# A change to a kernel

A Trainium2 kernel in Tile for eight cores. Each change is traced through the code before it is run; then its result is given, and at the end why.

## The inputs

From the reference program:

~~~python
kernel_name = 'mk_seq_postln_d1_jaxref_r4_f3a9bd'
~~~

The reference program's inputs, by name, type and shape, before any split over the cores:

~~~text
L0_attn_x: bfloat16 [8, 512, 256]
L0_attn_Wqkv: bfloat16 [256, 768]
L0_attn_Wo: bfloat16 [256, 256]
L0_ffn_norm_weight: bfloat16 [256]
L0_ffn_router_w: bfloat16 [8, 256]
L0_ffn_sw1: bfloat16 [256, 1024]
L0_ffn_sb1: bfloat16 [1024]
L0_ffn_sw2: bfloat16 [1024, 256]
L0_ffn_sb2: bfloat16 [256]
L0_ffn_ew1: bfloat16 [8, 256, 1024]
L0_ffn_eb1: bfloat16 [8, 1024]
L0_ffn_ew2: bfloat16 [8, 1024, 256]
L0_ffn_eb2: bfloat16 [8, 256]
~~~

## The kernel

This version passes the check below. Parts that the changes do not touch are left out, as marked.

~~~python
from contextlib import ExitStack
import numpy as np
from concourse import mybir
import concourse.bass as bass
BF = mybir.dt.bfloat16
F32 = mybir.dt.float32
U32 = mybir.dt.uint32
AF = mybir.ActivationFunctionType
OP = mybir.AluOpType
AX = mybir.AxisListType
QK_MAX = 272.0
C = 96
def input_shard_spec():
    return {"L0_attn_x": (("core_a", "core_b", "hbm"), None, None)}
def _consts():
    p = np.arange(128)
    cb = np.zeros((128, 128 * 3 + C + 32), np.float32)
    cb[:, 0:128] = np.eye(128)
    cb[:, 128:256] = p[:, None] < p[None, :]
    cb[:, 256:384] = 1.0
    cb[:, 384:384 + C] = np.arange(1, C + 1)[None]
    cb[:, 384 + C - 1] = -1.0
# ... lines 23 to 29 left out
    tab = np.concatenate([np.tile(cos, (8, 1)), np.tile(sin, (8, 1))], 1)
# ... lines 31 to 48 left out
def kernel(tc, ins, outs):
# ... lines 50 to 56 left out
    with (
        tc.tile_pool(name="w", bufs=1) as wp,
        tc.tile_pool(name="s", bufs=2) as sp,
    ):
        x_sb = wp.tile([128, 4, 256], BF, name="x_sb")
        nc.sync.dma_start(out=x_sb[:], in_=x[0].rearrange("(a p) d -> p a d", p=128))
        cb = wp.tile([128, 384 + C + 32], BF, name="cb")
        nc.scalar.dma_start(out=cb[:, 0:128], in_=cb_d[:, 0:128])
        wqkv = wp.tile([128, 2, 768], BF, name="wqkv")
# ... lines 66 to 68 left out
        tab = wp.tile([128, 2, 512], BF, name="tab")
        nc.scalar.dma_start(out=tab[:], in_=tab_d[:].rearrange("p (c n) -> p c n", c=2))
        nc.sync.dma_start(out=wqkv[:, :, 512:768], in_=wsrc[:, :, 512:768])
        cf = wp.tile([128, 203], F32, name="cf")
        nc.sync.dma_start(out=cf[:], in_=cf_d[:])
        nc.sync.dma_start(out=cb[:, 128:], in_=cb_d[:, 128:])
        R = wp.tile([128, 128], BF, name="R")
# ... lines 76 to 80 left out
        wo = wp.tile([128, 2, 256], BF, name="wo")
        nc.sync.dma_start(out=wo[:], in_=ins["L0_attn_Wo"].rearrange("(c p) n -> p c n", p=128))
        sw1 = wp.tile([128, 2, 1024], BF, name="sw1")
        nc.sync.dma_start(out=sw1[:], in_=ins["L0_ffn_sw1"].rearrange("(c p) n -> p c n", p=128))
        w1a = wp.tile([128, 8, 2, 1024], BF, name="w1a")
        w2a = wp.tile([128, 8, 8, 256], BF, name="w2a")
        w1 = [w1a[:, e] for e in range(8)]
        w2 = [w2a[:, e] for e in range(8)]
        for e in range(8):
            nc.sync.dma_start(out=w1[e], in_=ins["L0_ffn_ew1"][e].rearrange("(c p) n -> p c n", p=128))
            nc.sync.dma_start(out=w2[e], in_=ins["L0_ffn_ew2"][e].rearrange("(c p) n -> p c n", p=128))
        yb = wp.tile([128, 2, 256], BF, name="yb")
# ... lines 93 to 95 left out
        sbb = wp.tile([128, 256], BF, name="sbb")
        nc.sync.dma_start(out=sbb[:], in_=ins["L0_ffn_sb2"].rearrange("(o n) -> o n", o=1).to_broadcast([128, 256]))
        sw2 = wp.tile([128, 8, 256], BF, name="sw2")
# ... lines 99 to 108 left out
        V, A, P, T = nc.vector, nc.scalar, nc.gpsimd, nc.tensor
        clk = dict(P=12.6, A=9.0, D=9.2, G=9.4)
        ev = {}
        INF = 1e9
        def rdy(keys):
            return max([ev.get(k, INF) if isinstance(k, (str, tuple)) else k for k in keys] + [0.0])
        def run(e, cost, dep=0.0, key=None):
            s = max(clk[e], dep)
            clk[e] = s + cost
            if key is not None:
                ev[key] = clk[e] + 0.1
            return clk[e] + 0.1
        TICK = 3.41333
        tick = {2: 2000, 3: 4000}
        def rate():
            k = int(clk["P"] / TICK)
            if tick.get(k - 1, 0) < 3060:
                return 0.000833
            return 0.000513 if tick.get(k - 2, 0) >= 3060 else 0.000417
        def count(c, n):
            clk["P"] += c
            k = int(clk["P"] / TICK)
            tick[k] = tick.get(k, 0) + n
        def mm(out, lhsT, rhs, start=True, stop=True, n=None, par=1, w=1.0, lo=0.027):
            T.matmul(out, lhsT=lhsT, rhs=rhs, start=start, stop=stop)
            n = n or rhs.free_size()
            count(max(lo, n * rate() / par + 0.001), n * w)
        def tp(out, in_, idn, k=1):
            T.transpose(out, in_, idn)
            count(k * (128 * rate() + 0.001), 128)
        def pend():
            return clk["P"] + 0.2
        def pick(ca, cd, dep):
            ta = max(clk["A"], dep) + ca + (0.8 if nS < 32 else 0)
            td = max(clk["D"], dep) + cd
            return "A" if ta <= td else "D"
        pools = {}
        def S_tile(dt=F32):
            return pools["S"].tile([128, 2, 512 if dt == F32 else 1024], dt, name="S", tag="S", bufs=2)
        ring = [("m", 0), ("m", 1), ("m", 2)]
        ph = dict(m=0, b=None)
        bfree = {k: 0.0 for k in ring}
        def bank_ready(k=0):
            return bfree[ring[(ph["m"] + k) % len(ring)]]
        def bank(dt=F32):
            ph["b"] = ring[ph["m"] % len(ring)]
            ph["m"] += 1
            t = ph["b"][0]
            return pools[t].tile([128, 512 if dt == F32 else 1024], dt, name=t, tag=t, bufs=3 if t == "m" else 4)
        def release(t, b=None):
            bfree[b or ph["b"]] = t + 0.1
        def all_banks():
            stack["S"].close()
            stack["n"] = ExitStack()
            pools["n"] = stack["n"].enter_context(tc.tile_pool(name="psn", bufs=1, space=bass.MemoryType.PSUM))
            i = ph["m"] % 3
            o = [ring[(i + j) % 3] for j in range(3)]
            n = [("n", j) for j in range(4)]
            for k in n:
                bfree[k] = clk["A"] + 0.1
            st_[1]["hs"] = sp.tile([128, 4, 512], BF, name="hs1", tag="big", bufs=1)[:].rearrange("p a (b c) -> p (a b) c", c=256)
            ring[:] = [o[0], o[1], o[2], n[0], n[1], n[2], n[3]]
            ph["m"] = 0
        stack = {}
        nS = 0
        def evac(kind, out, in_, n, sc=None, key=None, eng=None):
            d = pend()
            ca, cd = n / 1200 + 0.06, n / 960 + 0.07
            e = eng or pick(ca, cd, d)
            if e == "A":
                if sc is None:
                    A.copy(out, in_)
                else:
                    A.activation(out, in_, AF.Copy, scale=sc)
            elif sc is None:
                V.tensor_copy(out, in_)
            else:
                V.tensor_scalar(out=out, in0=in_, scalar1=sc, scalar2=None, op0=OP.mult)
            return run(e, ca if e == "A" else cd, d, key)
        ET = mybir.EngineType
        with tc.manual_schedule(engines={ET.PE, ET.Activation, ET.DVE, ET.Pool}):
            for k in ("m", "O", "S"):
                stack[k] = ExitStack()
                pools[k] = stack[k].enter_context(tc.tile_pool(name="ps" + k, bufs=1, space=bass.MemoryType.PSUM))
            wz = wp.tile([128, 512], BF, name="wz")
# ... lines 194 to 197 left out
            va = wp.tile([128, 4, 16, 17], BF, name="va")
            vaf = va[:].rearrange("p a h f -> p (a h f)")
            P.memset(va[:, :, :, 16:17], 1.0)
            def dummy():
                b = bank()
                mm(b[:, 0:512], wz[:, 0:128], wz[:])
                release(clk["P"] - 0.1)
            xr = wp.tile([128, 4, 256], F32, name="xr")
            P.tensor_copy(xr[:], x_sb[:])
            xT = wp.tile([128, 2, 512], BF, name="xT")
            for c in range(2):
                pt = bank(BF)
                for a in range(4):
                    tp(pt[:, a * 128:(a + 1) * 128], x_sb[:, a, c * 128:(c + 1) * 128], ident)
                release(evac("x", xT[:, c, :], pt[:, 0:512], 512, eng="AD"[1 - c]))
            wr = sp.tile([128, 6, 256], BF, name="ysb", tag="ysb")[:].rearrange("p a b -> p (a b)")[:, 0:1024].rearrange("p (c n) -> p c n", c=2)
            src = wqkv[:, :, 0:512].rearrange("p c (h s f) -> p c h s f", s=2, f=8)
# ... lines 215 to 224 left out
            kTa = wp.tile([128, 2, 512], BF, name="kTa")
            kT = [kTa[:, g] for g in range(2)]
            q4a = wp.tile([128, 8, 512], BF, name="q4a")
            q4f = q4a[:].rearrange("p a n -> p (a n)")
            q4 = [[q4a[:, g * 4 + j] for j in range(4)] for g in range(2)]
            def rope(dstt, pa, raw, lo, n):
                t1 = sp.tile([128, 512], BF, name="t1", tag="t1", bufs=2)
                t2 = sp.tile([128, 512], BF, name="t2", tag="t2", bufs=2)
                V.tensor_tensor(out=t1[:, :n], in0=pa, in1=tab[:, 0, lo:lo + n], op=OP.mult)
                V.tensor_tensor(out=t2[:, :n], in0=raw, in1=tab[:, 1, lo:lo + n], op=OP.mult)
                yield
                V.tensor_tensor(out=dstt, in0=t1[:, :n], in1=t2[:, :n], op=OP.add)
                yield
            def proj(pairs, off, lo, n):
                for c in range(2):
                    for o, w in pairs:
                        mm(o, w[:, c, off:off + 128], xT[:, c, lo:lo + n], start=c == 0, stop=c == 1)
            def kproj(g):
# ... lines 243 to 246 left out
                raw = sp.tile([128, 512], BF, name="raw", tag="raw", bufs=2)
# ... lines 248 to 254 left out
            def qmask(g, lo, n):
                for j in range(4):
                    V.tensor_scalar(out=q4[g][j][:, lo:lo + n], in0=qr[g][:, lo:lo + n], scalar1=cf[:, 191 + j:192 + j], scalar2=None, op0=OP.mult)
            kTz = sp.tile([128, 4, 512], BF, name="kTz", tag="big", bufs=1)
            P.memset(kTz[:], 0.0)
            def kzero(g):
                for b in range(2):
                    r = slice(b * 64, (b + 1) * 64)
                    P.tensor_copy(kTz[r, 2 * g + b, :], kTa[r, g, :])
                    run("G", 0.6, rdy([f"k{g}"]), f"kz{g}")
            qra = wp.tile([128, 2, 512], BF, name="qra")
# ... lines 266 to 283 left out
            def qrest(g):
# ... lines 285 to 288 left out
                raw = sp.tile([128, 512], BF, name="raw", tag="raw", bufs=2)
# ... lines 290 to 298 left out
            def vproj():
                for a2 in range(2):
                    yield ["bank", 15.5]
                    pv = bank()
                    for j in range(2):
                        a = a2 * 2 + j
                        for c in range(2):
                            mm(pv[:, j * 256:(j + 1) * 256], xT[:, c, a * 128:(a + 1) * 128], wqkv[:, c, 512:768], start=c == 0, stop=c == 1)
                    release(evac("v", va[:, a2 * 2:a2 * 2 + 2, :, 0:16], pv[:].rearrange("p (a h f) -> p a h f", f=16, a=2), 512, key="va", eng="D"))
                    if a2 == 0:
                        ev.pop("va")
            Rt = wp.tile([128, 90], F32, name="Rt")
            ngb = wp.tile([128, 64], BF, name="ngb")
            rw = wp.tile([128, 2, 8], F32, name="rw")
# ... lines 313 to 316 left out
            meanf = wp.tile([128, 128], F32, name="meanf")
# ... lines 318 to 333 left out
            on = [wp.tile([128, 256], BF, name=f"on{q}") for q in range(4)]
            PAIRS = [(g, j) for g in range(2) for j in range(4)]
            Ot = {}
            pts = {}
            def emit_S(n, full=False):
# ... lines 339 to 348 left out
                if not full:
                    clk["P"] += 0.1
                pt = sp.tile([128, 2, 512], BF, name="pt", tag="pt", bufs=6)
                A.activation(pt[:].rearrange("p a b -> p (a b)"), st[:].rearrange("p a b -> p (a b)"), AF.Exp, scale=0.25)
                t = run("A", 0.905, pend(), f"x{n}")
                pts[n] = pt
            def emit_AV(n):
                pt = pts.pop(n)
                q, (g, j) = n // 8, PAIRS[n % 8]
                if n % 8 == 0:
                    Ot[q] = pools["O"].tile([128, 16, 17], F32, name="O", tag="O", bufs=1)
                O = Ot[q]
                for b in range(2):
                    h = g * 8 + b * 4 + j
                    for kt in range(4):
                        mm(O[:, h, :], pt[:, b, kt * 128:(kt + 1) * 128], va[:, kt, h, :], start=kt == 0, stop=kt == 3)
                clk["P"] += 0.1
                if n % 8 == 7:
                    rec = sp.tile([128, 16, 1], F32, name="rec", tag="rec")
                    V.reciprocal(rec[:], O[:, :, 16:17])
                    V.tensor_tensor(out=on[q][:].rearrange("p (h f) -> p h f", f=16), in0=O[:, :, 0:16], in1=rec[:].to_broadcast([128, 16, 16]), op=OP.mult)
                    run("D", 0.63, pend(), f"on{q}")
            hs0 = wp.tile([128, 8, 256], BF, name="hs0")
            x1 = wp.tile([128, 4, 256], F32, name="x1")
            nT = wp.tile([128, 4, 2, 128], BF, name="nT")
            cmb = wp.tile([128, 4, 8], BF, name="cmb")
# ... lines 375 to 377 left out
            for hf in range(2):
                st_[hf] = dict(
                    nb=wp.tile([128, 2, 256], BF, name=f"nb{hf}"),
                    msk=wp.tile([128, 2, 8], BF, name=f"msk{hf}"), G=wp.tile([128, 2, 768], BF, name=f"G{hf}"),
                    mine=wp.tile([128, 2, 256], BF, name=f"mine{hf}"),
                )
            st_[0]["hs"] = hs0[:]
            def ln_stats(src, tag):
                st6 = sp.tile([128, 6], F32, name="st6" + tag, tag="st6" + tag)
                mv = sp.tile([128, 2], F32, name="mv" + tag, tag="mv" + tag, bufs=3)
                V.bn_stats(st6[:], src)
                V.bn_aggr(mv[:], st6[:])
                return mv
            def rsqrt(out, in_):
                P.tensor_tensor(out=out, in0=in_, in1=cf[:, 138:139], op=OP.pow)
            def norm_stats(r):
                mv = ln_stats(r[:], "a")
                ve = sp.tile([128, 2], F32, name="ve", tag="ve")
                V.tensor_scalar(out=ve[:, 0:1], in0=mv[:, 1:2], scalar1=1e-5, scalar2=None, op0=OP.add)
                V.scalar_tensor_tensor(out=ve[:, 1:2], in0=ve[:, 0:1], scalar=1e-8, in1=mv[:, 1:2], op0=OP.mult, op1=OP.add)
                rs = sp.tile([128, 2], F32, name="rs", tag="rs", bufs=3)
                rsqrt(rs[:, 1:2], ve[:, 1:2])
                rsqrt(rs[:, 0:1], ve[:, 0:1])
                return mv, rs
            def combine_weights(pb, vm, mask, out):
                den = sp.tile([128, 1], F32, name="den", tag="den")
                V.tensor_scalar(out=pb[:], in0=pb[:], scalar1=1.0, scalar2=None, op0=OP.add)
                V.reciprocal(pb[:], pb[:])
                V.max(vm[:], pb[:])
                V.scalar_tensor_tensor(out=den[:], in0=vm[:, 0:1], scalar=1e-6, in1=vm[:, 1:2], op0=OP.add, op1=OP.add)
                V.reciprocal(den[:], den[:])
                V.scalar_tensor_tensor(out=out, in0=pb[:], scalar=den[:], in1=mask, op0=OP.mult, op1=OP.mult)
            okh = wp.tile([1, 4], F32, name="okh")
            fl1 = wp.tile([1, 1], mybir.dt.int32, name="fl1")
            MAX_COUNT = C - 1.0
            ENG = (ET.PE, ET.Activation, ET.DVE, ET.Pool, ET.SP)
            def h_tile():
                return sp.tile([128, 8, C], BF, name="hT", tag="hT", bufs=8)[:].rearrange("p a b -> p (a b)")
            def guard_att():
                sq = [h_tile()[:, 0:512] for _ in range(4)]
                for i, (t, ks) in enumerate(((kT[0], ["k0"]), (kT[1], ["k1"]), (qr[0], ["q0_1"]), (qr[1], ["q1_1"]))):
                    yield ["np"] + ks
                    P.tensor_tensor(out=sq[i], in0=t, in1=t, op=OP.mult)
                    run("G", 1.15, rdy(ks), f"sq{i}")
                yield ["sq0", "sq1", "sq2", "sq3", "bank"]
                b = bank()
                for i in range(4):
                    mm(b[32 * i:32 * i + 32, :], bd32, sq[i], par=4)
                mx = sp.tile([128, 1], F32, name="mx", tag="mx")
                ok = sp.tile([128, 1], BF, name="ok", tag="ok")
                V.tensor_reduce(mx[:], b[:], axis=AX.X, op=OP.max)
                release(run("D", 0.6, pend()))
                V.tensor_scalar(out=ok[:], in0=mx[:], scalar1=QK_MAX, scalar2=None, op0=OP.is_le)
                t = run("D", 0.2)
                yield [t, "bank"]
                b = bank()
                mm(b[0:1, 0:1], ok[:], ones[:, 0:1])
                V.tensor_copy(okh[:, 2:3], b[0:1, 0:1])
                t = run("D", 0.12, pend())
                release(t)
                ev["att"] = t
            def fbank(dt=F32):
                return bank(dt)
            def guard():
                yield ["att", "fl2", "x13", "cm3", "nTb3"]
                V.tensor_reduce(okh[:, 3:4], okh[:, 0:3], axis=AX.X, op=OP.add)
                V.tensor_copy(fl1[:], okh[:, 3:4])
                yield [run("D", 0.2) + 0.5]
                with tc.If(nc.values_load(fl1[0:1, 0:1], engines=ENG, min_val=0, max_val=144) < 144):
                    redo()
                for e in clk:
                    clk[e] += 0.5
                clk["P"] += 0.5
                ev["if"] = clk["P"]
            def redo():
                ds = bass.ds
                def f2(t):
                    return t.rearrange("p a b -> p (a b)")
                kf, qf, xf, x1f = f2(kTa[:]), f2(qra[:]), f2(xr[:]), f2(x1[:])
                nTf = nT[:].rearrange("p q c n -> p (q c n)")
                w1f = w1a[:].rearrange("p e c n -> p (e c n)")
                w2f = w2a[:].rearrange("p e m n -> p (e m n)")
                half = [sp.tile([128, 2, 512], BF, name="pt", tag="pt", bufs=6) for _ in range(4)]
# ... lines 461 to 463 left out
                qz = sp.tile([128, 128], BF, name="qz", tag="qz", bufs=1)
                col = sp.tile([128, 8], F32, name="col", tag="col", bufs=1)
                cf8 = sp.tile([128, 4, 8], F32, name="cf8", tag="cf8", bufs=1)
                cb8 = sp.tile([128, 8], BF, name="cb8", tag="cb8", bufs=1)
                with tc.For_i(0, 4) as q:
                    with tc.For_i(0, 2) as g:
                        with tc.For_i(0, 8) as h:
                            nm, dn = col[:, 0:1], col[:, 1:2]
                            V.tensor_scalar(out=qz[:], in0=qf[:, ds(g * 512 + q * 128, 128)], scalar1=cf[:, ds(h + 195, 1)], scalar2=None, op0=OP.mult)
                            sc = fbank()
                            T.matmul(sc[:], lhsT=qz[:], rhs=kf[:, ds(g * 512, 512)], start=True, stop=True)
                            V.tensor_reduce(nm, sc[:], axis=AX.X, op=OP.max)
# ... lines 476 to 493 left out
                    r = sp.tile([128, 256], F32, name="r", tag="r", bufs=3)
                    V.tensor_tensor(out=r[:], in0=pw[:, 0:256], in1=xf[:, ds(q * 256, 256)], op=OP.add)
                    pt = fbank()
                    for c in range(2):
                        T.transpose(pt[:, c * 128:(c + 1) * 128], r[:, c * 128:(c + 1) * 128], identf)
                    rT = sp.tile([128, 2, 128], F32, name="rT", tag="rT")
                    V.tensor_copy(f2(rT[:]), pt[:, 0:256])
                    pl = fbank()
                    for c in range(2):
                        T.matmul(pl[:, 0:8], lhsT=rT[:, c, :], rhs=rw[:, c, :], start=c == 0, stop=c == 1)
                    mv, rs = norm_stats(r)
                    nbq = osf
                    V.tensor_scalar(out=nbq, in0=r[:], scalar1=mv[:, 0:1], scalar2=rs[:, 1:2], op0=OP.subtract, op1=OP.mult)
                    pt = fbank(BF)
                    for c in range(2):
                        T.transpose(pt[:, c * 128:(c + 1) * 128], nbq[:, c * 128:(c + 1) * 128], ident)
                        V.tensor_scalar(out=nTf[:, ds(q * 256 + c * 128, 128)], in0=pt[:, c * 128:(c + 1) * 128], scalar1=nw[:, c:c + 1], scalar2=None, op0=OP.mult)
                    vm = sp.tile([128, 8], F32, name="vm", tag="vm", bufs=3)
                    vi = sp.tile([128, 8], U32, name="vi", tag="vi")
                    lg = sp.tile([128, 8], F32, name="lg", tag="lg", bufs=3)
                    vif = sp.tile([128, 2], F32, name="vif", tag="vif")
                    m1 = sp.tile([128, 8], F32, name="m1", tag="m1")
                    pb = sp.tile([128, 8], F32, name="pb", tag="pb", bufs=3)
                    V.tensor_copy(lg[:], pl[:, 0:8])
                    V.max(vm[:], lg[:])
                    V.max_index(vi[:], vm[:], lg[:])
                    V.tensor_copy(vif[:], vi[:, 0:2])
# ... lines 521 to 527 left out
                    V.tensor_copy(cG.rearrange("p (t i s) -> p t i s", t=2, s=32)[:, :, :, 31], cb8[:].rearrange("p (t i) -> p t i", t=2))
                    pt = fbank(BF)
                    for t in range(2):
                        T.transpose(pt[:, t * 128:(t + 1) * 128], cG[:, t * 128:(t + 1) * 128], ident)
                    V.tensor_copy(cT, pt[:, 0:256])
                    b = fbank()
                    for t in range(2):
                        T.matmul(b[:, 0:256], lhsT=cT[:, t * 128:(t + 1) * 128], rhs=yb[:, t, :], start=t == 0, stop=t == 1)
# ... lines 536 to 539 left out
                with tc.For_i(0, 8) as m:
                    b = fbank()
                    for c in range(2):
                        T.matmul(b[:], lhsT=f2(sw1[:])[:, ds(m * 128 + c * 1024, 128)], rhs=nT[:, :, c, :], start=c == 0, stop=c == 1)
                    for hf in range(2):
                        A.activation(f2(st_[hf]["hs"])[:, ds(m * 256, 256)], b[:, hf * 256:(hf + 1) * 256], AF.Relu, bias=Rt[:, ds(m + 64, 1)])
                with tc.For_i(0, 8) as e:
                    with tc.For_i(0, 2) as u:
                        for m in range(4):
                            b = fbank()
                            for c in range(2):
                                T.matmul(b[:], lhsT=w1f[:, ds(e * 2048 + u * 512 + (c * 1024 + m * 128), 128)], rhs=nT[:, :, c, :], start=c == 0, stop=c == 1)
                            A.activation(half[m // 2][:, m % 2, :], b[:], AF.Relu, bias=Rt[:, ds(e * 8 + u * 4 + m, 1)])
                        for q in range(4):
                            b = fbank()
                            for m in range(4):
                                T.matmul(b[:, 0:256], lhsT=half[m // 2][:, m % 2, q * 128:(q + 1) * 128], rhs=w2f[:, ds(e * 2048 + u * 1024 + m * 256, 256)], start=m == 0, stop=m == 3)
                            V.scalar_tensor_tensor(out=x1[:, q, :], in0=b[:, 0:256], scalar=cf8[:].rearrange("p q e -> p (q e)")[:, ds(e + q * 8, 1)], in1=x1[:, q, :], op0=OP.mult, op1=OP.add)
                for t in [st_[0]["nb"], st_[1]["nb"], st_[0]["G"], st_[1]["G"], cmb] + live + [t for t, n in live_h.values() if n]:
                    P.memset(t[:], 0.0)
            def chain(q):
                hf, tt = q // 2, q % 2
                s = st_[hf]
                yield [f"on{q}", "bank"]
                onT = sp.tile([128, 2, 128], BF, name="onT", tag="onT")
                pt = bank(BF)
                for c in range(2):
                    tp(pt[:, c * 128:(c + 1) * 128], on[q][:, c * 128:(c + 1) * 128], ident)
                t = evac("o", onT[:].rearrange("p a b -> p (a b)"), pt[:, 0:256], 256)
                release(t)
                yield [t, "bank"]
                pw = bank()
                for c in range(2):
                    mm(pw[:, 0:256], onT[:, c, :], wo[:, c, :], start=c == 0, stop=c == 1)
                r = sp.tile([128, 256], F32, name="r", tag="r", bufs=3)
                V.tensor_tensor(out=r[:], in0=pw[:, 0:256], in1=xr[:, q, :], op=OP.add)
                t = run("D", 0.34, pend())
                release(t)
                yield [t, "bank"]
                pt = bank()
                for c in range(2):
                    tp(pt[:, c * 128:(c + 1) * 128], r[:, c * 128:(c + 1) * 128], identf, 2)
                rT = sp.tile([128, 2, 128], F32, name="rT", tag="rT")
                tn = evac("r", rT[:].rearrange("p a b -> p (a b)"), pt[:, 0:256], 256)
                release(tn)
                mv, rs = norm_stats(r)
                t = run("D", 1.1)
                run("G", 0.5, t, f"rs{q}")
                run("G", 0.5)
                yield [tn, "bank"]
                pl = bank()
                for c in range(2):
                    mm(pl[:, 0:8], rT[:, c, :], rw[:, c, :], start=c == 0, stop=c == 1, n=512)
                vm = sp.tile([128, 8], F32, name="vm", tag="vm", bufs=3)
                vi = sp.tile([128, 8], U32, name="vi", tag="vi")
                lg = sp.tile([128, 8], F32, name="lg", tag="lg", bufs=3)
                vif = sp.tile([128, 2], F32, name="vif", tag="vif")
                m1 = sp.tile([128, 8], F32, name="m1", tag="m1")
                V.tensor_copy(lg[:], pl[:, 0:8])
                release(run("D", 0.15, pend()))
                V.max(vm[:], lg[:])
                V.max_index(vi[:], vm[:], lg[:])
                V.tensor_copy(vif[:], vi[:, 0:2])
                V.tensor_scalar(out=m1[:], in0=iota8, scalar1=vif[:, 0:1], scalar2=None, op0=OP.is_equal)
                V.scalar_tensor_tensor(out=s["msk"][:, tt, :], in0=iota8, scalar=vif[:, 1:2], in1=m1[:], op0=OP.is_equal, op1=OP.add)
                tm = run("D", 1.1)
                yield ["np", f"rs{q}", tm - 1.0]
                V.tensor_scalar(out=s["nb"][:, tt, :], in0=r[:], scalar1=mv[:, 0:1], scalar2=rs[:, 1:2], op0=OP.subtract, op1=OP.mult)
                run("D", 0.33, ev[f"rs{q}"], f"nb{q}")
# ... lines 609 to 611 left out
                pb = sp.tile([128, 8], F32, name="pb", tag="pb", bufs=3)
                nrs = sp.tile([128, 1], F32, name="nrs", tag="nrs")
                V.tensor_scalar(out=nrs[:], in0=rs[:, 1:2], scalar1=-1.0, scalar2=None, op0=OP.mult)
                A.activation(pb[:], lg[:], AF.Exp, scale=nrs[:])
                te = run("A", 0.1, run("D", 0.1))
                yield [tm, "bank"]
                pc = bank()
                if tt:
                    mm(pc[:, 0:8], ones, s["msk"][:, 0, :], start=True, stop=False)
                mm(pc[:, 0:8], tri, s["msk"][:, tt, :], start=not tt, stop=True)
                if tt:
                    for u in range(2):
                        mm(pc[:, 8:16], ones, s["msk"][:, u, :], start=u == 0, stop=u == 1)
                pos = sp.tile([128, 8], F32, name="pos", tag="pos")
                V.scalar_tensor_tensor(out=pos[:], in0=pc[:, 0:8], scalar=1.0, in1=s["msk"][:, tt, :], op0=OP.add, op1=OP.mult)
                tpos = run("D", 0.12, pend())
                if tt:
                    okm = sp.tile([1, 8], F32, name="okm", tag="okm")
                    V.tensor_scalar(out=okm[:], in0=pc[0:1, 8:16], scalar1=MAX_COUNT, scalar2=None, op0=OP.is_le)
                    run("D", 0.08)
                release(clk["D"])
                Gv = s["G"][:, tt, 512:768].rearrange("p (e s) -> p e s", s=32)
                V.tensor_tensor(
                    out=s["G"][:, tt, 0:512].rearrange("p (e s) -> p e s", s=64),
                    in0=iota1[:, 0:64].unsqueeze(1).to_broadcast([128, 8, 64]),
                    in1=pos[:].unsqueeze(2).to_broadcast([128, 8, 64]), op=OP.is_equal)
                V.tensor_tensor(
                    out=Gv[:, :, 0:31],
                    in0=iota1[:, 64:95].unsqueeze(1).to_broadcast([128, 8, 31]),
                    in1=pos[:].unsqueeze(2).to_broadcast([128, 8, 31]), op=OP.is_equal)
                run("D", 1.05, tpos, f"G{q}")
                if tt:
                    V.tensor_reduce(okh[:, hf:hf + 1], okm[:], axis=AX.X, op=OP.add)
                    run("D", 0.1)
                    if hf:
                        ev["fl2"] = clk["D"]
                yield [f"nb{q}", "bank"]
                pt = bank(BF)
                for c in range(2):
                    tp(pt[:, c * 128:(c + 1) * 128], s["nb"][:, tt, c * 128:(c + 1) * 128], ident)
                e = pick(0.5, 0.42, pend())
                for c in range(2):
                    if e == "A":
                        A.activation(nT[:, q, c, :], pt[:, c * 128:(c + 1) * 128], AF.Copy, scale=nw[:, c:c + 1])
                    else:
                        V.tensor_scalar(out=nT[:, q, c, :], in0=pt[:, c * 128:(c + 1) * 128], scalar1=nw[:, c:c + 1], scalar2=None, op0=OP.mult)
                release(run(e, 0.5 if e == "A" else 0.42, pend(), f"nTb{q}"))
                yield ["np", te]
                combine_weights(pb, vm, s["msk"][:, tt, :], cmb[:, q, :])
                t = run("D", 1.15, te)
                P.tensor_copy(Gv[:, :, 31], cmb[:, q, :])
                run("G", 0.2, t, f"cm{q}")
            def shared(hf, lo, n, qs):
                s = st_[hf]
                per = 512 // n
                for m0 in range(0, 8, per):
                    yield [f"nTb{q}" for q in qs] + ["bank", 24.0]
                    b = bank()
                    for j in range(per):
                        for c in range(2):
                            mm(b[:, j * n:(j + 1) * n], sw1[:, c, (m0 + j) * 128:(m0 + j + 1) * 128], nT[:, qs[0]:qs[-1] + 1, c, :], start=c == 0, stop=c == 1)
                    ca, cd = per * (n / 1200 + 0.06), per * (n / 960 + 0.07)
                    e = pick(ca, cd, pend())
                    for j in range(per):
                        o, i, bi = s["hs"][:, m0 + j, lo:lo + n], b[:, j * n:(j + 1) * n], sb1T[:, m0 + j:m0 + j + 1]
                        if e == "A":
                            A.activation(o, i, AF.Relu, bias=bi)
                        else:
                            V.tensor_scalar(out=o, in0=i, scalar1=bi, scalar2=0.0, op0=OP.add, op1=OP.max)
                    release(run(e, ca if e == "A" else cd, pend(), f"hs{hf}_{lo}"))
            def moe_gather(hf):
                s = st_[hf]
                qs = (2 * hf, 2 * hf + 1)
                XT = sp.tile([128, 2, 8, C], BF, name="XT", tag="XT")
                s["XT"] = XT
                live.append(XT)
                for lo, wd, o in ((0, 64, 0), (64, 32, 512)):
                    for c in range(2):
                        yield [f"G{q}" for q in qs] + [f"nb{q}" for q in qs] + ["bank"] + ([f"cm{q}" for q in qs] if lo else [])
                        pg = bank()
                        for tt in range(2):
                            mm(pg[:, 0:8 * wd], s["nb"][:, tt, c * 128:(c + 1) * 128], s["G"][:, tt, o:o + 8 * wd], start=tt == 0, stop=tt == 1)
                        release(evac("g", XT[:, c, :, lo:lo + wd], pg[:, 0:8 * wd].rearrange("p (e s) -> p e s", s=wd), 8 * wd, nw[:, c:c + 1], key=f"XT{hf}_{lo}_{c}"))
            def moe_ffn1(hf):
                s = st_[hf]
                xk = [f"XT{hf}_{lo}_{c}" for lo in (0, 64) for c in range(2)]
                s["hT"] = {}
                for e in range(8):
                    h = sp.tile([128, 8, C], BF, name="hT", tag="hT", bufs=8)
                    for m0 in (0, 4):
                        yield xk + ["bank", 22.5 + 3.2 * e]
                        s["hT"][e] = h
                        live_h[hf, e] = [h, 2]
                        b = bank()
                        for j in range(4):
                            for c in range(2):
                                mm(b[:, j * C:(j + 1) * C], w1[e][:, c, (m0 + j) * 128:(m0 + j + 1) * 128], s["XT"][:, c, e, :], start=c == 0, stop=c == 1)
                        g = pick(0.9, 0.42, pend())
                        hv = h[:, m0:m0 + 4, C - 1:C]
                        bv = b[:, 0:4 * C].rearrange("p (m s) -> p m s", s=C)[:, :, 0:C - 1]
                        if g == "A":
                            for j in range(4):
                                A.activation(h[:, m0 + j, 0:C - 1], b[:, j * C:(j + 1) * C - 1], AF.Relu, bias=eb1T[:, e, m0 + j:m0 + j + 1])
                            P.memset(hv, 0.0)
                        else:
                            V.tensor_tensor(out=h[:, m0:m0 + 4, 0:C - 1], in0=bv, in1=ngbe[:, e, m0:m0 + 4].unsqueeze(2).to_broadcast([128, 4, C - 1]), op=OP.max)
                            P.tensor_copy(hv, eb1T[:, e, m0:m0 + 4].unsqueeze(2))
                        release(run(g, 0.9 if g == "A" else 0.47, pend(), f"h{hf}_{e}_{m0}"))
                        run("G", 0.1)
            def moe_aux(hf):
                s = st_[hf]
                qs = (2 * hf, 2 * hf + 1)
                ST = wp.tile([128, 6, 256], BF, name=f"ST{hf}")
                ws = sp.tile([128, 6], F32, name="ws", tag="ws")
                wt8 = sp.tile([128, 6, 8], F32, name="wt8", tag="wt8")
                s["ST"], s["ws"] = ST, ws
                live.extend([ST, ws])
                yield [f"G{q}" for q in qs] + [f"cm{q}" for q in qs] + ["bank"]
                pws = bank()
                for t6 in range(6):
                    for tt in range(2):
                        mm(pws[:, t6 * 8:t6 * 8 + 8], s["G"][:, tt, t6 * 128:(t6 + 1) * 128], cmb[:, 2 * hf + tt, :], start=tt == 0, stop=tt == 1)
                V.tensor_tensor(out=wt8[:].rearrange("p a b -> p (a b)"), in0=pws[:, 0:48], in1=wmask, op=OP.mult)
                release(run("D", 0.13, pend()))
                V.tensor_reduce(ws[:], wt8[:], axis=AX.X, op=OP.add)
                V.tensor_scalar(out=ws[:, 4:6], in0=ws[:, 4:6], scalar1=vcol, scalar2=None, op0=OP.add)
                run("D", 0.5, 0, f"ws{hf}")
                for lo, hi in ((0, 4), (4, 6)):
                    yield ["bank"]
                    pt = bank(BF)
                    for t6 in range(lo, hi):
                        for tt in range(2):
                            o = (t6 - lo) * 256 + tt * 128
                            tp(pt[:, o:o + 128], s["G"][:, tt, t6 * 128:(t6 + 1) * 128], ident)
                    release(evac("s", ST[:, lo:hi, :].rearrange("p a b -> p (a b)"), pt[:, 0:(hi - lo) * 256], (hi - lo) * 256, key=f"ST{hf}_{lo}"))
            def moe_ffn2(hf):
                s = st_[hf]
                ysb = sp.tile([128, 6, 256], BF, name="ysb", tag="ysb")
                s["ysb"] = ysb
                live.append(ysb)
                for t6 in (0, 1, 4, 2, 3, 5):
                    es, lo, w = ((2 * t6, 2 * t6 + 1), 0, 64) if t6 < 4 else (tuple(range(4 * (t6 - 4), 4 * (t6 - 4) + 4)), 64, 32)
                    for i, e in enumerate(es):
                        pass
                    yield [f"h{hf}_{e}_{m}" for e in es for m in (0, 4)] + [f"ws{hf}", "bank"] + [24.1 + 3.2 * e for e in es]
                    py = bank()
                    for e in es:
                        live_h[hf, e][1] -= 1
                    for m in range(8):
                        for i, e in enumerate(es):
                            mm(py[i * w:(i + 1) * w, 0:256], s["hT"][e][:, m, lo:lo + w], w2[e][:, m, :], start=m == 0, stop=m == 7, par=len(es))
                    if t6 < 4:
                        release(evac("y", ysb[:, t6, :], py[:, 0:256], 256, s["ws"][:, t6:t6 + 1], key=f"y{hf}_{t6}"))
                    else:
                        V.scalar_tensor_tensor(out=ysb[:, t6, :], in0=py[:, 0:256], scalar=s["ws"][:, t6:t6 + 1], in1=yb[:, t6 - 4, :], op0=OP.mult, op1=OP.add)
                        release(run("D", 0.34, pend(), f"y{hf}_{t6}"))
            def moe_out(hf, tt):
                s = st_[hf]
                q = 2 * hf + tt
                ks = [f"hs{hf}_{tt * 128}"] if hf == 0 else ["hs1_0"]
                yield [f"y{hf}_{t}" for t in range(6)] + ks + [f"ST{hf}_0", f"ST{hf}_4", f"x1{q}", "bank", 50.0, "if"]
                o = bank()[:, 0:256]
                bk = ph["b"]
                sl = slice(tt * 128, (tt + 1) * 128)
                for m in range(8):
                    mm(o, s["hs"][:, m, sl], sw2[:, m, :], start=m == 0, stop=False)
                for t6 in range(6):
                    mm(o, s["ST"][:, t6, sl], s["ysb"][:, t6, :], start=False, stop=t6 == 5)
                z = sp.tile([128, 256], F32, name="z", tag="z")
                V.tensor_tensor(out=z[:], in0=o, in1=x1[:, q, :], op=OP.add)
                release(run("D", 0.34, pend()), bk)
                mv = ln_stats(z[:], "z")
                rs = sp.tile([128, 1], F32, name="rz", tag="rz")
                V.tensor_scalar(out=rs[:], in0=mv[:, 1:2], scalar1=1e-5, scalar2=None, op0=OP.add)
                rsqrt(rs[:], rs[:])
                run("G", 0.5, run("D", 0.9), f"rz{q}")
                yield ["np", f"rz{q}"]
                V.tensor_scalar(out=s["mine"][:, tt, :], in0=z[:], scalar1=mv[:, 0:1], scalar2=rs[:], op0=OP.subtract, op1=OP.mult)
                run("D", 0.33, ev[f"rz{q}"], f"mine{q}")
                if tt == 1:
                    send(hf)
            def send(hf):
                s = st_[hf]
                every = [wp.tile([128, 8, 256], BF, name=f"every{hf}_{tt}") for tt in range(2)]
                with tc.collective(replica_groups=[list(range(8))], shared_outs=[e[:] for e in every], sems=2) as cc:
                    for tt in range(2):
                        cc.remote_dma_broadcast_einops(every[tt][:], s["mine"][:, tt, :], remote_sem=cc.sems[tt], repeat="R p f -> S p R f")
                    for tt in range(2):
                        cc.wait_inc(cc.sems[tt], 16, acquire=[every[tt][:]])
                        q = 2 * hf + tt
                        nc.sync.dma_start(out=outs[0][:, q * 128:(q + 1) * 128, :].rearrange("r p d -> p r d"), in_=every[tt][:])
            tasks = []
            def add(pri, gen):
                try:
                    w = next(gen)
                except StopIteration:
                    return
                tasks.append([pri, gen, w])
                tasks.sort(key=lambda t: t[0])
            def advance(t):
                try:
                    t[2] = next(t[1])
                except StopIteration:
                    tasks.remove(t)
            def wait_of(w):
                r = 0.0
                for k in w:
                    if k == "bank":
                        r = max(r, bank_ready())
                    elif k == "bank2":
                        r = max(r, bank_ready(1))
                    elif k != "np":
                        r = max(r, rdy([k]))
                return r
            nA = 0
            cnt = dict(A=0)
            clk["P"] = 14.1
            tick[4] = 3900
            for _ in qkfirst(0):
                pass
            add(1, qkfirst(1))
            add(2, vproj())
            add(3, qrest(0))
            add(4, qrest(1))
            add(5, small())
            add(6, guard_att())
            add(14, guard())
# ... lines 839 to 857 left out
            while tasks or nA < 32:
                t = clk["P"]
                hit = True
                while hit:
# ... lines 862 to 867 left out
                if nS < 32 and nS - nA < 6:
                    g = PAIRS[nS % 8][0]
                    cand.append((rdy([f"k{g}", f"q{g}_{nS // 8}", f"x{nS - 2}"]) - 0.1, "S"))
                if nA < nS:
                    w = [f"x{nA}", "va"] + ([f"on{nA // 8 - 1}"] if nA % 8 == 0 and nA else [])
                    cand.insert(0 if nS - nA >= 4 else len(cand), (rdy(w), "AV"))
                for tk in tasks:
                    if "np" not in tk[2]:
                        cand.append((wait_of(tk[2]), tk))
                nps = [wait_of(tk[2]) for tk in tasks if "np" in tk[2]]
                if not cand and not nps:
                    break
                ok = [c for c in cand if c[0] <= t + 0.03]
                if not ok:
                    tn = min([c[0] for c in cand] + nps)
                    assert tn < INF, [tk[2] for tk in tasks]
                    if tn - t > 0.15 and nA < 32 and bank_ready() <= t:
                        dummy()
# ... lines 886 to 916 left out
~~~

## The check

Each version is built for the chip and then run in the instruction-level simulator with its race detector on. The run must end, and the outputs must be finite and agree with the reference within bounds. A version can fail by a data race, a semaphore race, a deadlock, NaN or inf, wrong values, a read of memory that it has not written, or a refusal by the build. The simulator fills memory that was never written with NaN and refuses most reads of bytes that still belong to an earlier tile. Tile gives a tile its slot at its first write; tiles of one tag take their slots in the order in which the code first writes them, while other ready work may be reordered; a deadlock over slots is found when the kernel is built. The race detector takes semaphore waits and drains, with what follows from them, as order. Queue order serves between TensorE's matmuls and transposes, except in the row-tile case below; on another engine it does not order a compute instruction's write after an earlier compute instruction's read, whatever the distance. It also counts as data races, when nothing orders them, two engines on one PSUM bank and 32-partition quadrant, reads included; two matmuls from different row tiles of one tiling mode into one bank and quadrant; and two Pool instructions in which different Q7 cores both read or both write the same 16 partitions, the cores being counted from each operand's start partition. A wait on an engine's compute instruction covers its earlier compute instructions. Most reads of SBUF or PSUM bytes last written under another tensor's name are refused, padding included.

## Change 1, to the kernel above

~~~diff
--- before.py
+++ after.py
@@ -408,6 +408,7 @@
                 V.reciprocal(den[:], den[:])
                 V.scalar_tensor_tensor(out=out, in0=pb[:], scalar=den[:], in1=mask, op0=OP.mult, op1=OP.mult)
             okh = wp.tile([1, 4], F32, name="okh")
+            ncol = [wp.tile([1, 8], mybir.dt.int32, name=f"ncol{hf}") for hf in range(2)]
             fl1 = wp.tile([1, 1], mybir.dt.int32, name="fl1")
             MAX_COUNT = C - 1.0
             ENG = (ET.PE, ET.Activation, ET.DVE, ET.Pool, ET.SP)
@@ -627,6 +628,8 @@
                 tpos = run("D", 0.12, pend())
                 if tt:
                     okm = sp.tile([1, 8], F32, name="okm", tag="okm")
+                    V.tensor_scalar(out=ncol[hf][:], in0=pc[0:1, 8:16], scalar1=1.0, scalar2=C - 1.0, op0=OP.max, op1=OP.min)
+                    run("D", 0.08, 0, f"n{hf}")
                     V.tensor_scalar(out=okm[:], in0=pc[0:1, 8:16], scalar1=MAX_COUNT, scalar2=None, op0=OP.is_le)
                     run("D", 0.08)
                 release(clk["D"])
@@ -696,6 +699,11 @@
                 s = st_[hf]
                 xk = [f"XT{hf}_{lo}_{c}" for lo in (0, 64) for c in range(2)]
                 s["hT"] = {}
+                yield [f"n{hf}"] + xk + [21.0]
+                _, cols = nc.values_load_multi_w_load_instructions(ncol[hf][0:1, :], engines=(ET.PE,), min_val=1, max_val=C - 1, skip_runtime_bounds_check_because="the counts were clamped to this range when they were written")
+                shape = [T.shape_register(8 * hf + e) for e in range(8)]
+                for e in range(8):
+                    T.move_shape([shape[e]], [[(1, cols[e])]])
                 for e in range(8):
                     h = sp.tile([128, 8, C], BF, name="hT", tag="hT", bufs=8)
                     for m0 in (0, 4):
@@ -705,7 +713,10 @@
                         b = bank()
                         for j in range(4):
                             for c in range(2):
-                                mm(b[:, j * C:(j + 1) * C], w1[e][:, c, (m0 + j) * 128:(m0 + j + 1) * 128], s["XT"][:, c, e, :], start=c == 0, stop=c == 1)
+                                T.matmul(
+                                    b[:, j * C:(j + 1) * C - 1].shape_from_register(shape[e]), lhsT=w1[e][:, c, (m0 + j) * 128:(m0 + j + 1) * 128],
+                                    rhs=s["XT"][:, c, e, 0:C - 1].shape_from_register(shape[e]), start=c == 0, stop=c == 1)
+                                count(64 * rate() + 0.001, 64)
                         g = pick(0.9, 0.42, pend())
                         hv = h[:, m0:m0 + 4, C - 1:C]
                         bv = b[:, 0:4 * C].rearrange("p (m s) -> p m s", s=C)[:, :, 0:C - 1]
~~~

### Trace

1. The diff, hunk by hunk.
 - Hunk 1 adds `ncol`, two SBUF tiles [1, 8] int32 in pool `wp`, of 32 bytes of data each.
 - Hunk 2, in `chain` for `tt` = 1, adds a VectorE `tensor_scalar` from PSUM `pc[0:1, 8:16]` into `ncol[hf]`, clamped to 1..95, and sets the model key `n{hf}`.
 - Hunk 3, at the head of `moe_ffn1`, adds a yield, loads the eight counts into TensorE registers, and makes eight shape registers numbered `8 * hf + e`, each set to `(1, cols[e])`.
 - Hunk 4 replaces the up-projection `mm` by a `T.matmul` whose output and moving operand take their length from `shape[e]`, and charges the clock model 64 columns.

2. Hunk 1. Two small tiles with distinct names `ncol0` and `ncol1` in a `bufs=1` pool. Growth is small, so no space sum is needed. Each tile is written once by the main flow, and each half has its own.

3. Hunk 2: are the counts valid when read? For `tt` = 1 the two lines `mm(pc[:, 8:16], ones, s["msk"][:, u, :], start=u == 0, stop=u == 1)` sum both masks over 128 partitions, so row 0 holds the token counts of the half. VectorE may read PSUM, and the output is SBUF int32. The op takes one PSUM tensor, within the one-PSUM-input limit. `release(clk["D"])` comes after both reads, and Tile places the semaphores on `pc`. The clamp, max with 1.0 then min with `C - 1.0` = 95, gives 1..95. For q = 1 it writes `ncol0`, for q = 3 `ncol1`. No fault is visible.

4. Hunk 3: does the register load see written bytes? `yield [f"n{hf}"] + xk + [21.0]` holds the task until `run("D", 0.08, 0, f"n{hf}")` has been traced, since a missing key counts as `INF`. So the load is traced after the write, under the name `ncol{hf}`, and Tile orders TensorE's load after VectorE's write. The declared bounds 1 and 95 match the clamp. Shape numbers run 0..7 for `hf` = 0 and 8..15 for `hf` = 1, so the halves do not share one. Whether more live registers fit is not shown by the printed lines; the Trainium skill does not say.

5. Hunk 4: are the operands legal? For j = 0 the output starts at column 0 and covers up to 95 columns; j = 3 covers 288..382 of the 512 fp32 of one bank. The moving operand is `s["XT"][:, c, e, 0:C - 1]`, step 1, up to 95 columns, and the register entry is step 1, count n. Both operands get the same n, so input and output lengths agree. Both c trips of a group use the same `shape[e]`, so accumulation covers equal columns.

6. Do the accumulation bits survive? Each j opens with `start=c == 0` and closes with c = 1 before the next j starts. The j = 1 start clears the bits of the whole bank, but the j = 0 group is finished and its data stay. The Trainium skill's PSUM page says that only bits are cleared and that unwritten bytes keep their old data. So the n columns of each group are right. The same statement leaves a question: what do the columns from n to 94 hold?

7. Which columns are read? VectorE's path takes `bv = b[:, 0:4 * C].rearrange("p (m s) -> p m s", s=C)[:, :, 0:C - 1]`, 4 × 95 columns. ScalarE's path takes `b[:, j * C:(j + 1) * C - 1]`, also 95 columns per j. Neither is shortened by the register, and neither path is touched by the diff. Before the change, all 96 columns of each j were written by `mm`, so both reads were covered.

8. Can every count be 95, making the gap empty? A half has 256 tokens (two blocks of 128), and `msk` has two ones per token: one for `vif[:, 0:1]`, one for `vif[:, 1:2]`. The eight counts therefore sum to 512. Eight counts of 95 would need at least 760. At least one expert must have n < 95, whatever the inputs are. The mean is 64.

9. Run by hand with n = 64. For j = 0, columns 0..63 are written and 64..94 are not; the evacuation reads 0..94. For j = 1, columns 96..159 are written and 160..190 are not. For j = 3, 288..351 are written and 352..382 are not. That is 31 fp32 columns per j on 128 partitions. With a count of 90, the gap is five columns per j, and still nonempty.

10. Does some other line fill the gap? `b = bank()` takes a fresh tile of tag `"m"` or `"n"`. Between it and the evacuation only the eight new matmuls write it; no memset or full-width write stands there. The slot's bytes were used before by other tiles, such as attention and projection banks, so the gap holds bytes of an earlier tile, or bytes never written in a fresh slot. The rule for the simulator refuses the first, and the second is NaN. The gap closes on neither evacuation path.

11. Could the zero weights downstream excuse it? Unused slots have `ws` zero, and their rows in `ST` are zero, so finite stale values would vanish from the result. That is likely why the narrowing looks harmless. The refusal comes at the evacuation's read, before any masking, so this does not help.

12. The remaining places. Column 95 of `h` is still written by `P.memset(hv, 0.0)` or `P.tensor_copy(hv, ...)`, on SBUF only, so GpSimd touches no PSUM. Dropping column 95 of the product is sound, since neither evacuation reads it. `count(64 * rate() + 0.001, 64)` changes only the scheduling model. The body of `redo` is partly left out, but its printed lines do not use `ncol` or the shape registers.

13. Weighing. The register load and the clamp are covered by the yield key and by Tile's dependency on `ncol{hf}`. The certain fault is the full 95-column evacuation of a bank whose groups were written only to n columns, with at least one n below 95 in each half. It needs no particular timing. The forecast is that the simulator stops at the first such evacuation in `moe_ffn1`, reading PSUM columns that the new tile never wrote.

Verdict before the run: it reads memory that it has not written, or goes out of bounds (chance of passing: 7 in 100).

### Result

The version read memory that it had not written, or went out of bounds.

~~~text
concourse.bass_interp.WorkerFailure: Worker process crashed during simulation: 1 (exit code 1), 2 (exit code 1), 3 (exit code 1), 4 (exit code 1), 5 (exit code 1), 6 (exit code 1), 7 (exit code 1), 8 (exit code 1)
Worker 1 raised RuntimeError: Attempt to read data for psum tensor m_1362 (id: 91) accessed memory that's potentially conflicting with
- m_1238 (line 157, id: 83)
(The other workers' errors are in this exception's `raised`, and on stderr.)
~~~

## Trying a fix

Step 10 found this fault. `m_1362` is the new `m` tile read at an evacuation, and `m_1238`, from line 157, the earlier tile whose bytes remain beyond column n. A zeroed bank serves both evacuation paths and keeps the narrowed matmuls; other errors are not printed.

~~~diff
--- before.py
+++ after.py
@@ -712,4 +712,5 @@
                         live_h[hf, e] = [h, 2]
                         b = bank()
+                        V.memset(b[:, 0:4 * C], 0.0)
                         for j in range(4):
                             for c in range(2):
~~~

The memset writes all 384 fp32 columns, within the 512 of one bank, so every evacuated column belongs to the new tile. The matmuls overwrite the first n columns of each group, and the rest stay zero, as the empty slots gave before. It adds 32 VectorE instructions and no space. The build already accepted the registers. What remains is a second fault behind the first, in the register-shaped operands or their ordering, since the run stopped early. Chance of passing: 80 in 100.

The patched version passed the check.

The run confirms the cure on the simulator: zeros under the tile's own name fill the columns that the narrowed matmuls leave, and no second fault showed. It was not run on a chip. The narrowing stays. Given up is an overlap: each group's first matmul now waits for a VectorE memset of its bank. The clock model does not charge those 32 memsets; a `run("D", ...)` beside them would mend that.

## Why change 1 failed

The deciding rule is the check's: bytes that still belong to an earlier tile may as a rule not be read, and a tile from `bank()` gets a reused PSUM slot. Before the change, the full-width `mm` wrote all 96 columns of each `j`, so every column that either evacuation reads already belonged to the new tile.

On a chip the gap would return old PSUM data. The PSUM page says the accumulate flag clears bits, not data. Finite leftovers meet zero rows of `s["ST"]` and vanish, but stale bits that read as inf or NaN might not. Whether that occurs is not settled.

The trace in hindsight. The forecast was right. Steps 7 to 10 decided it: full 95-column reads, counts that cannot all be 95, and no line filling the gap. The result settles the doubt in step 10 between never-written and earlier-tile bytes: the reported bytes belonged to an earlier tile. Step 11's point that masking comes too late for the checker holds.

Two steps are loose. Step 3 speaks of "the two lines" that sum the masks; it is one line that a loop runs twice. Step 11 says unused slots have `ws` zero; for blocks 4 and 5 the code adds `vcol` to `ws[:, 4:6]`, and `vcol` is in lines left out, so zero is unshown. Step 4 left open whether the registers fit; the patched version, which keeps them all, shows that the builder accepts them.

To carry over. When a matmul's width is taken from a runtime register, compare it with the width of every later read of that PSUM tile, and ask what the remaining columns hold when the tile's slot is reused.
